# A change to a kernel

A Trainium2 kernel in raw Bass. Each change is traced through the code before it is run; then its result is given, and at the end why.

## The inputs

From the reference program:

~~~python
kernel_name = 'mk_gnn_resnorm_d1_gnn_r32_19520d'
_drawn_inputs = setup_inputs
def setup_inputs(seed: int=0):
    np.random.seed(seed)
    _w = jnp.asarray
    def _rec_inputs():
        import jax
        import jax.numpy as jnp
        _gk = jax.random.key(seed)
        x = -0.0008691 + 1 * jax.random.normal(jax.random.fold_in(_gk, 1), (3125, 64), jnp.float32)
        _s = jax.random.randint(jax.random.fold_in(_gk, 2), (25000,), 0, 3125, jnp.int32)
        _d = jax.random.randint(jax.random.fold_in(_gk, 3), (25000,), 0, 3125, jnp.int32)
        _loop = jnp.arange(3125, dtype=jnp.int32)
        src = jnp.concatenate([_s, _d, _loop])
        dst = jnp.concatenate([_d, _s, _loop])
        _o = jnp.argsort(dst, stable=True)
        src = src[_o]
        dst = dst[_o]
        edge_attr_8 = -0.000153872 + 1.00011 * jax.random.normal(jax.random.fold_in(_gk, 12), (53125, 8), jnp.float32)
        return (x, src, dst, edge_attr_8)
    x, src, dst, edge_attr_8 = _rec_inputs()
    def _L0_gnn_setup():
        import jax, jax.numpy as jnp
        import numpy as np
        N_NODES = 625
        N_EDGES = 31250
        C = 64
        H = 64
        N_BASIS = 8
        key = jax.random.key(seed)
        ks = jax.random.split(key, 10)
        def glorot(k, shape):
            fan_in, fan_out = (shape[0], shape[1])
            lim = np.sqrt(6.0 / (fan_in + fan_out)).astype(np.float32)
            return jax.random.uniform(k, shape, jnp.float32, -lim, lim)
        return {'p': jax.random.normal(ks[0], (N_NODES, C), jnp.float32), 'idx_i': jax.random.randint(ks[1], (N_EDGES,), 0, N_NODES), 'idx_j': jax.random.randint(ks[2], (N_EDGES,), 0, N_NODES), 'basis': jax.random.normal(ks[3], (N_EDGES, N_BASIS), jnp.float32), 'pp_W': glorot(ks[4], (C, C)), 'pp_b': jnp.zeros((C,), jnp.float32), 'pi_W1': glorot(ks[5], (2 * C, H)), 'pi_b1': jnp.zeros((H,), jnp.float32), 'pi_W2': glorot(ks[6], (H, H * N_BASIS)), 'ii_W': glorot(ks[7], (H, C)), 'ii_b': jnp.zeros((C,), jnp.float32)}
    _L0_gnn_all = _L0_gnn_setup()
    _L0_gnn_in = {k: v for k, v in _L0_gnn_all.items() if k in ('pp_W', 'pp_b', 'pi_W1', 'pi_b1', 'pi_W2', 'ii_W', 'ii_b')}
    del _L0_gnn_all
    return {'x': x, 'src': src, 'dst': dst, 'edge_attr_8': edge_attr_8, 'L0_gnn_pp_W': _L0_gnn_in['pp_W'], 'L0_gnn_pp_b': _L0_gnn_in['pp_b'], 'L0_gnn_pi_W1': _L0_gnn_in['pi_W1'], 'L0_gnn_pi_b1': _L0_gnn_in['pi_b1'], 'L0_gnn_pi_W2': _L0_gnn_in['pi_W2'], 'L0_gnn_ii_W': _L0_gnn_in['ii_W'], 'L0_gnn_ii_b': _L0_gnn_in['ii_b']}
def setup_inputs(seed=0):
    import zlib
    import numpy as np
    out = dict(_drawn_inputs(seed))
    spreads = {'L0_gnn_pp_b': (0.0, 0.1), 'L0_gnn_pi_b1': (0.0, 0.1), 'L0_gnn_ii_b': (0.0, 0.1)}
    factors = {}
    for name, (base, spread) in spreads.items():
        noise = np.random.default_rng([zlib.crc32(name.encode()), seed]).standard_normal(out[name].shape)
        drawn = base * np.exp(spread * noise) if base else spread * noise
        out[name] = jnp.asarray(drawn.astype(out[name].dtype))
    for name, factor in factors.items():
        out[name] = (out[name] * factor).astype(out[name].dtype)
    return out
~~~

## The kernel

This version passes the check below. Parts that the changes do not touch are left out, as marked.

~~~python
import concourse.bass as bass
from concourse import mybir
from contextlib import ExitStack
F32 = mybir.dt.float32
F16 = mybir.dt.float16
BF16 = mybir.dt.bfloat16
I32 = mybir.dt.int32
U32 = mybir.dt.uint32
ALU = mybir.AluOpType
ACT = mybir.ActivationFunctionType
AX = mybir.AxisListType
def gnn_residual_norm_kernel(nc, x, src, dst, basis, pp_w, pp_b, pi_w1, pi_b1, pi_w2, ii_w, ii_b, out):
    P = 128
    N, C = x.shape
    E = src.shape[0]
    NB = basis.shape[1]
    H = ii_w.shape[0]
    TG = 4
    DVE_TILE = 1
    TA = TG - 1
    TP = 2 * TG
    EP = P * TP
    PAIRS = -(-E // EP)
    GROUPS = 2 * PAIRS
    TILES = GROUPS * TG
    LAST = E - (PAIRS - 1) * EP
    LFULL, LREST = LAST // TP, LAST % TP
    assert PAIRS >= 4 and LFULL and LREST and C == H == 64
    HALF = (N + 1) // 2 + 1
    REST = N - HALF
    SB_COLS = HALF // 4
    assert HALF % 4 == 0 and SB_COLS <= 512
    BLK = -(-HALF // P)
    FULL = HALF // BLK
    HTAIL = (HALF - FULL * BLK, REST - FULL * BLK)
    USED = FULL + 1
    assert all(0 < n < BLK for n in HTAIL) and 96 <= FULL < P
    TABLE_CHUNKS = ((0, 8), (8, BLK))
    assert max(HTAIL) <= 8 and REST // BLK == FULL
    SPRAY = FULL // 16 * 16
    CHUNKS = [(lo, min(lo + 4, BLK)) for lo in range(0, BLK, 4)]
    b_parts_table = nc.dram_tensor("b_parts_table", (N + P, 2 * H), F16, kind="Internal").ap()
    a_table = nc.dram_tensor("a_table", (N, H), F32, kind="Internal").ap()
    b_table = nc.dram_tensor("b_table", (N + 1, H), F32, kind="Internal").ap()
    beyond_table = nc.dram_tensor("beyond_table", (PAIRS * EP,), F16, kind="Internal").ap()
    ctx = ExitStack()
    with ctx:
        def sb(name, shape, dt=F32):
            return ctx.enter_context(nc.sbuf_tensor(name, shape, dt))
        def sem(name):
            return ctx.enter_context(nc.semaphore(name))
        bank = [ctx.enter_context(nc.psum_tensor(f"bank{i}", [P, 512], F32)) for i in range(8)]
# ... lines 53 to 55 left out
        BASE = 256
        WIN = TG * P // 2
        index = sb("index", [P, 3, TILES], I32)
# ... lines 59 to 61 left out
        basis_sb = sb("basis_sb", [P, TILES, NB])
        x_sb = sb("x_sb", [P, 2, BLK, C])
# ... lines 64 to 68 left out
        iib_row = sb("iib_row", [P, C])
        iiw_sb = sb("iiw_sb", [H, C])
        ident = sb("ident", [P, P])
        node_i = sb("node_i", [P, HALF], I32)
        node_row = sb("node_row", [P, HALF], F16)
# ... lines 74 to 76 left out
        ab_sb = sb("ab_sb", [P, 2, 2, BLK, H])
# ... lines 78 to 82 left out
        src_f = sb("src_f", [P, TILES])
        upper = sb("upper", [P, TILES])
        valid = sb("valid", [P, TILES])
        dst_f = sb("dst_f", [P, TILES])
        base_row = sb("base_row", [1, PAIRS])
        beyond = sb("beyond", [P, TILES], F16)
# ... lines 89 to 92 left out
        flags = sb("flags", [1, GROUPS], I32)
        ones = sb("ones", [P, P])
        b_parts = sb("b_parts", [P, 2, BLK, 2, H], F16)
        place = sb("place", [P, TILES, 3])
# ... lines 97 to 106 left out
        prod = sb("prod", [P, 2, TG, NB + 1, C])
# ... lines 108 to 115 left out
        x_sum = sb("x_sum", [P, 2, BLK])
        xc = sb("xc", [P, 2, BLK, C])
        centre = sb("centre", [P, P])
        mean_of = sb("mean_of", [P, P])
        var = sb("var", [P, 2, BLK])
        std = sb("std", [P, 2, BLK])
        rstd = sb("rstd", [P, 2, BLK])
        eps = sb("eps", [P, 1])
        root_eps = sb("root_eps", [P, 1])
        s_index = sem("s_index")
        s_basis = sem("s_basis")
        s_iib = sem("s_iib")
        s_x = sem("s_x")
# ... lines 129 to 134 left out
        s_iota = sem("s_iota")
# ... lines 136 to 138 left out
        s_xc = sem("s_xc")
        s_p1 = sem("s_p1")
        s_th = sem("s_th")
        s_a_ps = sem("s_a_ps")
        s_b_ps = sem("s_b_ps")
        s_a = sem("s_a")
        s_b = sem("s_b")
        s_w2t = sem("s_w2t")
        s_w2c = sem("s_w2c")
        s_v = sem("s_v")
        s_vc = sem("s_vc")
        s_a_table = sem("s_a_table")
        s_b_table = sem("s_b_table")
        s_b_parts = sem("s_b_parts")
        s_b_parts_table = sem("s_b_parts_table")
        s_zeros = sem("s_zeros")
        s_edge_i = sem("s_edge_i")
        s_base = sem("s_base")
        s_beyond = sem("s_beyond")
        s_beyond_table = sem("s_beyond_table")
        s_outside = sem("s_outside")
        s_flags = sem("s_flags")
        extra = sem("extra")
# ... lines 162 to 165 left out
        windowed = sem("windowed")
# ... lines 167 to 188 left out
        s_centre = sem("s_centre")
# ... lines 190 to 194 left out
        stored = sem("stored")
        block = ctx.enter_context(nc.Block())
        def by_partition(t):
            return [t[h * HALF:h * HALF + FULL * BLK, :].rearrange("(p j) c -> p j c", j=BLK) for h in range(2)]
        def last_nodes(t, h):
            lo = h * HALF + FULL * BLK
            return t[lo:lo + HTAIL[h], :].rearrange("(o j) c -> o j c", o=1)
        first_x = x[0:USED * BLK, :].rearrange("(p j) c -> p j c", j=BLK)
        second_x = by_partition(x)[1]
        def write_table(eng, table, rows_of, h, ready, done):
            for lo, hi in TABLE_CHUNKS:
                eng.wait_ge(ready, (hi + 3) // 4)
                eng.dma_start(by_partition(table)[h][:, lo:hi, :], rows_of[0:FULL, h, lo:hi, :]).then_inc(done, 16)
                if lo == 0:
                    eng.dma_start(last_nodes(table, h), rows_of[FULL:USED, h, 0:HTAIL[h], :]).then_inc(done, 16)
        N_TABLE = 16 * 2 * (len(TABLE_CHUNKS) + 1)
        b_parts_rows = b_parts[:, :, :, :, :].rearrange("p h j a k -> p h j (a k)")
        @block.sync
        def _(sp):
            sp.dma_start(x_sb[0:SPRAY, 0, :, :], first_x[0:SPRAY, :, :]).then_inc(s_x, 16)
            sp.dma_start(x_sb[0:SPRAY, 1, :, :], second_x[0:SPRAY, :, :]).then_inc(s_x, 16)
            sp.dma_start(x_sb[SPRAY:USED, 0, :, :], first_x[SPRAY:USED, :, :]).then_inc(s_x, 16)
            sp.wait_ge(s_pre, 1)
            whole = (PAIRS - 1) * EP
            for i, v in ((2, dst), (0, src)):
                sp.dma_start(index[:, i, 0:TILES - TP].rearrange("p (q t) -> p q t", t=TP),
                             v[0:whole].rearrange("(q p t) -> p q t", p=P, t=TP)).then_inc(s_index, 16)
                sp.dma_start(index[0:LFULL, i, TILES - TP:TILES],
                             v[whole:E - LREST].rearrange("(p t) -> p t", t=TP)).then_inc(s_index, 16)
                sp.dma_start(index[LFULL:LFULL + 1, i, TILES - TP:TILES - TP + LREST],
                             v[E - LREST:E].rearrange("(p t) -> p t", p=1)).then_inc(s_index, 16)
            def load_beyond(i):
                sp.dma_start(win_beyond[:, :], beyond_table[bass.ds(i * EP, EP)].rearrange("(o e) -> o e", o=1).to_broadcast([P, EP])
                             ).then_inc(win_beyond_loaded, 16)
            def load_rows(i):
                first = sp.value_load(index[0:1, 2, bass.ds(TP * i, 1)], min_val=0, max_val=N - 1)
                sp.dma_start(win_rows[:, :, :].rearrange("p a k -> p (a k)"), b_parts_table[bass.ds(first, P), :]
                             ).then_inc(win_rows_loaded, 16)
            sp.wait_ge(s_beyond, 1)
            table = beyond_table.rearrange("(q p t) -> p q t", p=P, t=TP)
            by_pair = beyond[:, :].rearrange("p (q t) -> p q t", t=TP)
            sp.dma_start(table[:, 0:2, :], by_pair[:, 0:2, :]).then_inc(s_beyond_table, 16)
            sp.dma_start(table[:, 2:PAIRS, :], by_pair[:, 2:PAIRS, :]).then_inc(s_beyond_table, 16)
            write_table(sp, a_table, ab_sb[:, 0], 0, s_a, s_a_table)
            sp.wait_ge(s_beyond_table, 32)
            load_beyond(0)
            for h in range(2):
                write_table(sp, b_parts_table, b_parts_rows, h, s_b_parts, s_b_parts_table)
            sp.wait_ge(s_zeros, 1)
            sp.dma_start(b_parts_table[N:N + P, :], zeros[:, 0:2 * H].bitcast(F16)).then_inc(s_b_parts_table, 16)
            sp.dma_start(b_table[N:N + 1, :], zeros[0:1, 0:2 * H].bitcast(F32)).then_inc(s_b_table, 16)
            sp.dma_start(basis_sb[:, 0:TILES - TP, :].rearrange("p (q t) b -> p q (t b)", t=TP),
                         basis[0:whole, :].rearrange("(q p t) b -> p q (t b)", p=P, t=TP)).then_inc(s_basis, 16)
            sp.dma_start(basis_sb[0:LFULL, TILES - TP:TILES, :],
                         basis[whole:E - LREST, :].rearrange("(p t) b -> p t b", t=TP)).then_inc(s_basis, 16)
            sp.dma_start(basis_sb[LFULL:LFULL + 1, TILES - TP:TILES - TP + LREST, :],
                         basis[E - LREST:E, :].rearrange("(p t) b -> p t b", p=1)).then_inc(s_basis, 16)
            sp.wait_ge(s_index, 16 * 6)
            sp.wait_ge(s_b_parts_table, N_TABLE + 16)
            load_rows(0)
            write_table(sp, b_table, ab_sb[:, 1], 0, s_b, s_b_table)
            def load_window(i):
                sp.wait_ge(win_hot_ready, i)
                load_beyond(i)
                sp.wait_ge(windowed, 2 * i)
                load_rows(i)
            with sp.Fori(1, PAIRS) as i:
                load_window(i)
            for q, (lo, hi) in enumerate(CHUNKS):
                sp.wait_ge(normed, q + 1)
                for h, whole in enumerate(by_partition(out)):
                    sp.dma_start(whole[:, lo:hi, :], y[0:FULL, h, lo:hi, :]).then_inc(stored, 16)
                    if lo == 0:
                        sp.dma_start(last_nodes(out, h), y[FULL:USED, h, 0:HTAIL[h], :]).then_inc(stored, 16)
            sp.wait_ge(stored, 16 * (2 * len(CHUNKS) + 2))
        @block.gpsimd
        def _(pool):
            pool.memset(w_diag[:, :, :], 0.0)
            pool.memset(w1_diag[:, :, :, :], 0.0).then_inc(s_wclear, 1)
# ... lines 274 to 281 left out
            def fetch(slot, i, done, **how):
                for t in range(TG):
                    pool.indirect_dma_start(
                        rows[:, slot, t, :], None, (a_table, b_table)[i][:, :],
                        bass.IndirectOffsetOnAxis(stage[:, slot, i, t:t + 1].bitcast(U32), 0), **how
                    ).then_inc(done, 16)
            def gather(g, pair, slot, first):
                pool.wait_ge(staged, g + 1)
                if not first:
                    pool.wait_ge(h_added, g - 1)
                pool.sem_inc(pool_turns, 1)
                fetch(slot, 0, gathered[slot])
                outside_here = pool.value_load(flags[0:1, bass.ds(g, 1)], min_val=0, max_val=P * TG)
                with pool.If(outside_here > 0):
                    pool.wait_ge(gathered[slot], TG * 16 * (pair + 1))
                    pool.sem_inc(pool_turns, 1)
                    fetch(slot, 1, extra, compute_op=ALU.add)
                    pool.reg_add(extra_due, extra_due, TG * 16)
                    pool.wait_ge(extra, extra_due)
                pool.sem_inc(rows_whole, 1)
# ... lines 302 to 316 left out
            pool.reg_mov(extra_due, 0)
            pool.wait_ge(s_flags, 1)
            pool.wait_ge(s_a_table, N_TABLE)
            pool.wait_ge(s_b_table, N_TABLE + 16)
            gather(0, 0, 0, True)
            gather(1, 0, 1, True)
            gather(2, 1, 0, False)
# ... lines 324 to 336 left out
        def _(dve):
            v = nc.vector
            step = [0]
            def chain(inst):
                step[0] += 1
                inst.then_inc(s_dve, 1)
                dve.wait_ge(s_dve, step[0])
            v.memset(index[:, :, TILES - TP:TILES], 0)
            v.memset(basis_sb[:, TILES - TP:TILES, :], 0.0).then_inc(s_pre, 1)
            v.memset(zeros[:, :], 0.0).then_inc(s_zeros, 1)
            v.memset(ones[:, :], 1.0)
            v.memset(eps[:, :], 1e-5)
            v.memset(agg[:, HALF:USED * BLK], 0.0)
            dve.wait_ge(s_x, 16 * 6)
            for lo, hi in CHUNKS:
                v.tensor_copy(x_pairs[0:USED, lo:hi, :, :].rearrange("p j h c -> p h j c"), x_sb[0:USED, :, lo:hi, :]).then_inc(s_pairs, 1)
            dve.wait_ge(s_ident, 2)
            v.tensor_copy(ident16[:, :], ident[:, :])
            dve.wait_ge(s_index, 16 * 6)
            v.tensor_copy(base_row[:, :], index[0:1, 2, 0:TILES:TP]).then_inc(s_base, 1)
            chain(v.tensor_copy(dst_f[:, :], index[:, 2, :]))
            for b, (lo, hi) in enumerate(CHUNKS):
                dve.wait_ge(s_xt, b + 1)
                v.tensor_copy(x_turned[:, lo * USED:hi * USED], bank[b][:, 0:(hi - lo) * USED]).then_inc(s_xc, 1)
            dve.wait_ge(s_edge_i, 2)
            v.tensor_scalar(valid[:, :], edge_i[:, :], float(E), None, ALU.is_lt)
            v.tensor_tensor(beyond[:, :].rearrange("p (q t) -> p q t", t=TP),
                                  dst_f[:, :].rearrange("p (q t) -> p q t", t=TP),
                                  bank[3][:, BASE:BASE + PAIRS].unsqueeze(2).to_broadcast([P, PAIRS, TP]), ALU.subtract
                                  ).then_inc(s_beyond, 1)
# ... lines 367 to 375 left out
                            op=ALU.add).then_inc(s_outside, 1)
            chain(v.tensor_tensor(from_n[:, :], from_n[:, :], inside[:, :], ALU.mult))
            chain(v.tensor_tensor(index[:, 1, :], from_n[:, :], dst_f[:, :], ALU.add))
            def stage_index(g, slot):
                v.tensor_copy(stage[:, slot, :, :], index[:, 0:2, bass.ds(TG * g, TG)]).then_inc(staged, 1)
            stage_index(0, 0)
            stage_index(1, 1)
            def window_one_hot(i, first):
                dve.wait_ge(win_beyond_loaded, 16 * (i + 1))
                if not first:
                    dve.wait_ge(windowed, 2 * i)
                v.tensor_scalar(win_hot[:, :, :].rearrange("n p t -> n (p t)"), win_beyond[:, :], lane[:, 0:1], None,
                                ALU.is_equal).then_inc(win_hot_ready, 1)
            dve.wait_ge(s_w1, 16 * 3)
            for q, (lo, hi) in enumerate(CHUNKS):
                dve.wait_ge(s_a_ps, q + 1)
                v.tensor_tensor(ab_sb[0:USED, 0, :, lo:hi, :],
                                bank[q][0:USED, 0:(hi - lo) * P].rearrange("p (j h c) -> p h j c", h=2, c=H),
                                b1_row[0:USED, :, :].unsqueeze(2).to_broadcast([USED, 2, hi - lo, H]), ALU.add).then_inc(s_a, 1)
            window_one_hot(0, True)
            v.tensor_copy(flags[:, :], bank[3][0:1, BASE:BASE + GROUPS]).then_inc(s_flags, 1)
            for q, (lo, hi) in enumerate(CHUNKS):
                dve.wait_ge(s_b, q + 1)
                v.tensor_tensor(b_parts[0:USED, :, lo:hi, 1, :], ab_sb[0:USED, 1, :, lo:hi, :], b_parts[0:USED, :, lo:hi, 0, :],
                                ALU.subtract).then_inc(s_b_parts, 1)
            dve.wait_ge(s_w2t, 1)
            v.tensor_copy(w2_turned[:, :, :, :],
                          bank[4][0:H, :].rearrange("j (b k) -> j b k", k=H).unsqueeze(2).to_broadcast([H, NB, 2, H])
                          ).then_inc(s_w2c, 1)
            dve.wait_ge(s_v, 1)
            chain(v.tensor_copy(v_f[:, :], bank[5][:, :]))
            chain(v.tensor_copy(v_parts[:, 0, :], v_f[:, :]))
            v.tensor_tensor(v_parts[:, 1, :], v_f[:, :], v_parts[:, 0, :], ALU.subtract).then_inc(s_vc, 1)
            dve.wait_ge(s_iota, 1)
            v.tensor_copy(node_row[:, :], node_i[:, :])
            chain(v.tensor_copy(src_f[:, :], index[:, 0, :]))
            chain(v.tensor_scalar(upper[:, :], src_f[:, :], float(HALF), None, ALU.is_ge))
            v.scalar_tensor_tensor(out=place[:, :, 0], in0=upper[:, :], scalar=-float(HALF), in1=src_f[:, :],
                                   op0=ALU.mult, op1=ALU.add)
            chain(v.tensor_tensor(place[:, :, 2], upper[:, :], valid[:, :], ALU.mult))
            chain(v.tensor_tensor(place[:, :, 1], valid[:, :], place[:, :, 2], ALU.subtract))
            chain(v.memset(mean_of[:, :], 0.0))
            for h in range(2):
                last = v.memset(mean_of[64 * h:64 * h + 64, C * h:C * h + C], 1.0 / C)
            chain(last)
            v.tensor_tensor(centre[:, :], ident[:, :], mean_of[:, :], ALU.subtract).then_inc(s_centre, 1)
            chain(v.tensor_reduce(x_sum[0:USED, :, :], x_sb[0:USED, :, :, :], axis=AX.X, op=ALU.add))
            chain(v.scalar_tensor_tensor(out=xc[0:USED, :, :, :].rearrange("p h j c -> p (h j) c"),
                                         in0=x_sum[0:USED, :, :].rearrange("p h j -> p (h j)").unsqueeze(2).to_broadcast([USED, 2 * BLK, C]),
                                         scalar=-1.0 / C, in1=x_sb[0:USED, :, :, :].rearrange("p h j c -> p (h j) c"),
                                         op0=ALU.mult, op1=ALU.add))
            chain(v.tensor_scalar(xc[0:USED, :, :, :], xc[0:USED, :, :, :], 2.0, None, ALU.mult))
            dve.wait_ge(s_basis, 16 * 3)
            dve.wait_ge(s_iib, 16)
            chain(v.tensor_copy(prod[:, :, :, NB, :].rearrange("p s t c -> p (s t) c"),
                                iib_row[:, :].unsqueeze(1).to_broadcast([P, 2 * TG, C])))
            def take_h(g, pair, slot, stage_next):
                dve.wait_ge(gathered[slot], TG * 16 * (pair + 1))
                dve.wait_ge(rows_whole, g + 1)
                if stage_next:
                    stage_index(g + 2, slot)
                dve.wait_ge(windowed, g + 1)
                v.tensor_tensor(h_sb[:, slot, :, :], rows[:, slot, :, :],
                                turn_ps[slot][:, WIN:WIN + TG * H].rearrange("p (t k) -> p t k", k=H),
                                ALU.add).then_inc(h_added, 1)
                v.tensor_copy(basis_g[:, slot, :, :], basis_sb[:, bass.ds(TG * g, TG), :])
                dve.wait_ge(h_added, g + 1)
                v.tensor_copy(h_parts[:, slot, :, 0, :], h_sb[:, slot, :, :]).then_inc(h_high, 1)
                dve.wait_ge(h_high, g + 1)
                v.tensor_tensor(h_parts[:, slot, :, 1, :], h_sb[:, slot, :, :], h_parts[:, slot, :, 0, :],
                                ALU.subtract).then_inc(h_ready, 1)
            def products(g, slot):
                dve.wait_ge(hv_ready, TG * g + DVE_TILE + 1)
                v.tensor_tensor(prod[:, slot, DVE_TILE, 0:NB, :],
                                hv_ps[DVE_TILE % 2][:, :].rearrange("p (b c) -> p b c", c=C),
                                basis_g[:, slot, DVE_TILE, :].unsqueeze(2).to_broadcast([P, NB, C]),
                                ALU.mult).then_inc(dve_products, 1)
            def sum_products(g, slot):
                dve.wait_ge(act_products, TA * (g + 1))
                dve.wait_ge(dve_products, g + 1)
                v.tensor_reduce(z_sb[:, slot, :, :], prod[:, slot, :, :, :].rearrange("p t b c -> p t c b"),
                                axis=AX.X, op=ALU.add).then_inc(z_ready, 1)
            def one_hots(g, slot, first):
                if not first:
                    dve.wait_ge(parts_ready, g - 1)
                v.tensor_copy(place_g[:, slot, :, :], place[:, bass.ds(TG * g, TG), :]).then_inc(placed, 1)
                dve.wait_ge(placed, g + 1)
                if not first:
                    dve.wait_ge(scattered, TG * (g - 1))
                for t in range(TG):
                    v.tensor_scalar(onehot[:, slot, t, :], node_row[:, :], place_g[:, slot, t, 0:1], None,
                                    ALU.is_equal).then_inc(onehot_ready, 1)
            def group(g, pair, slot, first, more=True):
                take_h(g, pair, slot, more)
                if slot == 1 and more:
                    window_one_hot(pair + 1, False)
                sum_products(g - 1, 1 - slot)
                products(g, slot)
                one_hots(g - 1, 1 - slot, first)
            take_h(0, 0, 0, True)
            products(0, 0)
            for g in (1, 2, 3):
                group(g, g // 2, g % 2, g < 3)
            with dve.Fori(2, PAIRS - 1) as i:
                for slot in range(2):
                    group(2 * i + slot, i, slot, False)
            for g in (GROUPS - 2, GROUPS - 1):
                group(g, PAIRS - 1, g % 2, False, more=False)
            sum_products(GROUPS - 1, 1)
            one_hots(GROUPS - 1, 1, False)
            for b in (0, 2):
                dve.wait_ge(sums_done, b + 1)
                v.tensor_copy(agg[:, b * SB_COLS:(b + 1) * SB_COLS], sums_ps[b][:, 0:SB_COLS]).then_inc(agg_ready, 1)
            for q, (lo, hi) in enumerate(CHUNKS):
# ... lines 490 to 504 left out
        def _(act):
            a = nc.scalar
            act.dma_start(x_sb[SPRAY:FULL, 1, :, :], second_x[SPRAY:FULL, :, :]).then_inc(s_x, 16)
            act.dma_start(x_sb[FULL:USED, 1, 0:HTAIL[1], :], last_nodes(x, 1)).then_inc(s_x, 16)
            act.dma_start(x_sb[FULL:USED, 1, HTAIL[1]:BLK, :], x[0:BLK - HTAIL[1], :].rearrange("(o j) c -> o j c", o=1)).then_inc(s_x, 16)
            act.wait_ge(s_wclear, 1)
            for h in range(2):
                part = slice(64 * h, 64 * h + 64)
                act.dma_start(w_diag[part, h, :], pp_w[:, :]).then_inc(s_w, 16)
# ... lines 514 to 525 left out
            for q, (lo, hi) in enumerate(CHUNKS):
                act.wait_ge(s_b_ps, q + 1)
                b_ps = bank[4 + q][0:USED, 0:(hi - lo) * P].rearrange("p (j h c) -> p h j c", h=2, c=H)
                a.activation(ab_sb[0:USED, 1, :, lo:hi, :], b_ps, ACT.Copy)
                a.activation(b_parts[0:USED, :, lo:hi, 0, :], b_ps, ACT.Copy).then_inc(s_b, 1)
            write_table(act, b_table, ab_sb[:, 1], 1, s_b, s_b_table)
            act.dma_start(iib_row[:, :], ii_b.rearrange("(o c) -> o c", o=1).to_broadcast([P, C])).then_inc(s_iib, 16)
            def copy_h(g, slot):
                act.wait_ge(h_transposed, g + 1)
                a.activation(h_turned[:, slot, :, :], turn_ps[slot][:, 0:TG * P // 2].bitcast(F16).rearrange("p (t e) -> p t e", e=P),
                             ACT.Copy).then_inc(h_copied, 1)
            def products(g, slot, t):
                act.wait_ge(hv_ready, TG * g + t + 1)
                for b in range(NB):
                    last = a.activation(prod[:, slot, t, b, :], hv_ps[t % 2][:, b * C:(b + 1) * C], ACT.Copy,
                                        scale=basis_g[:, slot, t, b:b + 1])
                last.then_inc(act_products, 1)
            def messages(g, slot, first):
                act.wait_ge(z_ready, g + 1)
                if not first:
                    act.wait_ge(parts_ready, g - 1)
                a.activation(msg[:, slot, :, :], z_sb[:, slot, :, :], ACT.Tanh)
                a.activation(split[:, slot, :, 0, :], z_sb[:, slot, :, :], ACT.Tanh).then_inc(activated, 1)
            def group(g, slot, first_messages, back=True):
                copy_h(g, slot)
                for t in range(TG):
                    if t != DVE_TILE:
                        products(g, slot, t)
                    if t == 0 and back:
                        messages(g - 1, 1 - slot, first_messages)
# ... lines 556 to 574 left out
        def _(pe):
            m = nc.tensor
            pe.wait_ge(s_ident, 2)
            for j in range(BLK):
                if j % 4 == 0:
                    pe.wait_ge(s_pairs, j // 4 + 1)
                last = m.transpose(bank[j // 4][:, (j % 4) * USED:(j % 4 + 1) * USED],
                                   x_pairs[0:USED, j, :, :].rearrange("p h c -> p (h c)"), ident[0:USED, 0:USED])
                if j == BLK - 1:
                    pe.wait_ge(s_base, 1)
                    last = m.matmul(bank[3][:, BASE:BASE + PAIRS], ones[0:1, :], base_row[:, :], start=True, stop=True)
                if j % 4 == 3 or j == BLK - 1:
                    last.then_inc(s_xt, 1)
            pe.wait_ge(s_w, 16 * 4)
            for b, (lo, hi) in enumerate(CHUNKS):
                pe.wait_ge(s_xc, b + 1)
                m.matmul(bank[4 + b][:, 0:(hi - lo) * USED], w_diag[:, :, :].rearrange("p h c -> p (h c)"),
                         x_turned[:, lo * USED:hi * USED], start=True, stop=True).then_inc(s_p1, 1)
            pe.wait_ge(s_w1, 16 * 3)
            for i, ready in enumerate((s_a_ps, s_b_ps)):
                for j in range(BLK):
                    pe.wait_ge(s_th, j // 4 + 1 if i == 0 else len(CHUNKS))
# ... lines 597 to 605 left out
            pe.wait_ge(s_w2, 16 * 2)
            pe.wait_ge(s_a, len(CHUNKS))
            pe.wait_ge(s_b, len(CHUNKS))
            pe.wait_ge(s_flags, 1)
            w2_b = w2_sb[:, :].rearrange("k (j b) -> k b j", b=NB)
            for b in range(NB):
                last = m.transpose(bank[4][0:H, b * H:(b + 1) * H], w2_b[:, b, :], ident[0:H, 0:H])
# ... lines 613 to 622 left out
            def transpose_h(g, slot):
                pe.wait_ge(h_ready, g + 1)
                for t in range(TG):
                    last = m.transpose(turn_ps[slot][:, t * P // 2:(t + 1) * P // 2].bitcast(F16),
                                       h_parts[:, slot, t, :, :].rearrange("p a k -> p (a k)"), ident16[:, :])
                last.then_inc(h_transposed, 1)
# ... lines 629 to 654 left out
            def window_rows(g, pair, slot):
                pe.wait_ge(win_hot_ready, pair + 1)
                pe.wait_ge(win_rows_loaded, 16 * (pair + 1))
                for t in range(TG):
                    for part in range(2):
                        last = m.matmul(turn_ps[slot][:, WIN + t * H:WIN + (t + 1) * H], win_hot[:, :, TG * slot + t],
                                        win_rows[:, part, :], start=(part == 0), stop=(part == 1))
                last.then_inc(windowed, 1)
            def group(g, pair, slot, first=False, back=True, more=True):
                transpose_h(g, slot)
                for t in range(TG):
                    if back and t != 1:
                        scatter_tile(g - 2, slot, max(t - 1, 0))
                    times_v(g, slot, t, first)
                    if t == 1 and more:
                        window_rows(g + 1, pair + slot, 1 - slot)
                if back:
                    scatter_tile(g - 2, slot, TG - 1)
# ... lines 673 to 692 left out
_INS = ['x', 'src', 'dst', 'edge_attr_8', 'L0_gnn_pp_W', 'L0_gnn_pp_b', 'L0_gnn_pi_W1', 'L0_gnn_pi_b1',
        'L0_gnn_pi_W2', 'L0_gnn_ii_W', 'L0_gnn_ii_b']
def kernel(**inputs):
# ... lines 696 to 701 left out
    for name in _INS:
        a = _np.ascontiguousarray(inputs[name])
        arrays[f"in_{name}_dram"] = a
        args.append(nc.dram_tensor(f"in_{name}_dram", a.shape, _mybir.dt.from_np(a.dtype), kind="ExternalInput").ap())
    shape = inputs['x'].shape
    args.append(nc.dram_tensor("out_0_dram", tuple(shape), _mybir.dt.float32, kind="ExternalOutput").ap())
# ... lines 708 to 711 left out
~~~

## The check

Each version is built for the chip and then run in the instruction-level simulator with its race detector on. The run must end, and the outputs must be finite and agree with the reference within bounds. A version can fail by a data race, a semaphore race, a deadlock, NaN or inf, wrong values, a read of memory that it has not written, or a refusal by the build. The simulator fills memory that was never written with NaN and refuses most reads of bytes that still belong to an earlier tile.

## Change 1, to the kernel above

~~~diff
--- before.py
+++ after.py
@@ -24,6 +24,7 @@
     GROUPS = 2 * PAIRS
     TILES = GROUPS * TG
     LAST = E - (PAIRS - 1) * EP
+    EARLY = 2
     LFULL, LREST = LAST // TP, LAST % TP
     assert PAIRS >= 4 and LFULL and LREST and C == H == 64
     HALF = (N + 1) // 2 + 1
@@ -122,7 +123,9 @@
         rstd = sb("rstd", [P, 2, BLK])
         eps = sb("eps", [P, 1])
         root_eps = sb("root_eps", [P, 1])
-        s_index = sem("s_index")
+        s_dst = sem("s_dst")
+        s_src = sem("s_src")
+        s_first_basis = sem("s_first_basis")
         s_basis = sem("s_basis")
         s_iib = sem("s_iib")
         s_x = sem("s_x")
@@ -142,6 +145,7 @@
         s_a_ps = sem("s_a_ps")
         s_b_ps = sem("s_b_ps")
         s_a = sem("s_a")
+        s_b_high = sem("s_b_high")
         s_b = sem("s_b")
         s_w2t = sem("s_w2t")
         s_w2c = sem("s_w2c")
@@ -154,7 +158,10 @@
         s_zeros = sem("s_zeros")
         s_edge_i = sem("s_edge_i")
         s_base = sem("s_base")
+        s_base_ps = sem("s_base_ps")
+        s_eps = sem("s_eps")
         s_beyond = sem("s_beyond")
+        s_first_beyond = sem("s_first_beyond")
         s_beyond_table = sem("s_beyond_table")
         s_outside = sem("s_outside")
         s_flags = sem("s_flags")
@@ -216,13 +223,16 @@
             sp.dma_start(x_sb[SPRAY:USED, 0, :, :], first_x[SPRAY:USED, :, :]).then_inc(s_x, 16)
             sp.wait_ge(s_pre, 1)
             whole = (PAIRS - 1) * EP
-            for i, v in ((2, dst), (0, src)):
+            for i, v, done in ((2, dst, s_dst), (0, src, s_src)):
                 sp.dma_start(index[:, i, 0:TILES - TP].rearrange("p (q t) -> p q t", t=TP),
-                             v[0:whole].rearrange("(q p t) -> p q t", p=P, t=TP)).then_inc(s_index, 16)
+                             v[0:whole].rearrange("(q p t) -> p q t", p=P, t=TP)).then_inc(done, 16)
                 sp.dma_start(index[0:LFULL, i, TILES - TP:TILES],
-                             v[whole:E - LREST].rearrange("(p t) -> p t", t=TP)).then_inc(s_index, 16)
+                             v[whole:E - LREST].rearrange("(p t) -> p t", t=TP)).then_inc(done, 16)
                 sp.dma_start(index[LFULL:LFULL + 1, i, TILES - TP:TILES - TP + LREST],
-                             v[E - LREST:E].rearrange("(p t) -> p t", p=1)).then_inc(s_index, 16)
+                             v[E - LREST:E].rearrange("(p t) -> p t", p=1)).then_inc(done, 16)
+            by_pair = basis_sb[:, :, :].rearrange("p (q t) b -> p q (t b)", t=TP)
+            basis_by_pair = basis[0:whole, :].rearrange("(q p t) b -> p q (t b)", p=P, t=TP)
+            sp.dma_start(by_pair[:, 0:EARLY, :], basis_by_pair[:, 0:EARLY, :]).then_inc(s_first_basis, 16)
             def load_beyond(i):
                 sp.dma_start(win_beyond[:, :], beyond_table[bass.ds(i * EP, EP)].rearrange("(o e) -> o e", o=1).to_broadcast([P, EP])
                              ).then_inc(win_beyond_loaded, 16)
@@ -232,24 +242,18 @@
                              ).then_inc(win_rows_loaded, 16)
             sp.wait_ge(s_beyond, 1)
             table = beyond_table.rearrange("(q p t) -> p q t", p=P, t=TP)
-            by_pair = beyond[:, :].rearrange("p (q t) -> p q t", t=TP)
-            sp.dma_start(table[:, 0:2, :], by_pair[:, 0:2, :]).then_inc(s_beyond_table, 16)
-            sp.dma_start(table[:, 2:PAIRS, :], by_pair[:, 2:PAIRS, :]).then_inc(s_beyond_table, 16)
+            beyond_by_pair = beyond[:, :].rearrange("p (q t) -> p q t", t=TP)
+            sp.dma_start(table[:, 0:EARLY, :], beyond_by_pair[:, 0:EARLY, :]).then_inc(s_first_beyond, 16)
+            sp.dma_start(table[:, EARLY:PAIRS, :], beyond_by_pair[:, EARLY:PAIRS, :]).then_inc(s_beyond_table, 16)
             write_table(sp, a_table, ab_sb[:, 0], 0, s_a, s_a_table)
-            sp.wait_ge(s_beyond_table, 32)
+            sp.wait_ge(s_first_beyond, 16)
             load_beyond(0)
             for h in range(2):
                 write_table(sp, b_parts_table, b_parts_rows, h, s_b_parts, s_b_parts_table)
             sp.wait_ge(s_zeros, 1)
             sp.dma_start(b_parts_table[N:N + P, :], zeros[:, 0:2 * H].bitcast(F16)).then_inc(s_b_parts_table, 16)
             sp.dma_start(b_table[N:N + 1, :], zeros[0:1, 0:2 * H].bitcast(F32)).then_inc(s_b_table, 16)
-            sp.dma_start(basis_sb[:, 0:TILES - TP, :].rearrange("p (q t) b -> p q (t b)", t=TP),
-                         basis[0:whole, :].rearrange("(q p t) b -> p q (t b)", p=P, t=TP)).then_inc(s_basis, 16)
-            sp.dma_start(basis_sb[0:LFULL, TILES - TP:TILES, :],
-                         basis[whole:E - LREST, :].rearrange("(p t) b -> p t b", t=TP)).then_inc(s_basis, 16)
-            sp.dma_start(basis_sb[LFULL:LFULL + 1, TILES - TP:TILES - TP + LREST, :],
-                         basis[E - LREST:E, :].rearrange("(p t) b -> p t b", p=1)).then_inc(s_basis, 16)
-            sp.wait_ge(s_index, 16 * 6)
+            sp.wait_ge(s_dst, 16 * 3)
             sp.wait_ge(s_b_parts_table, N_TABLE + 16)
             load_rows(0)
             write_table(sp, b_table, ab_sb[:, 1], 0, s_b, s_b_table)
@@ -258,15 +262,27 @@
                 load_beyond(i)
                 sp.wait_ge(windowed, 2 * i)
                 load_rows(i)
-            with sp.Fori(1, PAIRS) as i:
+            cuts = [EARLY + (PAIRS - 1 - EARLY) * n // 3 for n in range(4)]
+            for n, (lo, hi) in enumerate(zip(cuts, cuts[1:])):
+                if n:
+                    sp.wait_ge(windowed, n)
+                sp.dma_start(by_pair[:, lo:hi, :], basis_by_pair[:, lo:hi, :]).then_inc(s_basis, 16)
+            sp.dma_start(basis_sb[0:LFULL, TILES - TP:TILES, :],
+                         basis[whole:E - LREST, :].rearrange("(p t) b -> p t b", t=TP)).then_inc(s_basis, 16)
+            sp.dma_start(basis_sb[LFULL:LFULL + 1, TILES - TP:TILES - TP + LREST, :],
+                         basis[E - LREST:E, :].rearrange("(p t) b -> p t b", p=1)).then_inc(s_basis, 16)
+            load_window(1)
+            sp.wait_ge(s_beyond_table, 16)
+            with sp.Fori(2, PAIRS) as i:
                 load_window(i)
             for q, (lo, hi) in enumerate(CHUNKS):
                 sp.wait_ge(normed, q + 1)
-                for h, whole in enumerate(by_partition(out)):
-                    sp.dma_start(whole[:, lo:hi, :], y[0:FULL, h, lo:hi, :]).then_inc(stored, 16)
+                for h, rows_out in enumerate(by_partition(out)):
+                    sp.dma_start(rows_out[:, lo:hi, :], y[0:FULL, h, lo:hi, :]).then_inc(stored, 16)
                     if lo == 0:
                         sp.dma_start(last_nodes(out, h), y[FULL:USED, h, 0:HTAIL[h], :]).then_inc(stored, 16)
             sp.wait_ge(stored, 16 * (2 * len(CHUNKS) + 2))
+            sp.wait_ge(s_b_table, N_TABLE + 16)
         @block.gpsimd
         def _(pool):
             pool.memset(w_diag[:, :, :], 0.0)
@@ -294,6 +310,7 @@
                 outside_here = pool.value_load(flags[0:1, bass.ds(g, 1)], min_val=0, max_val=P * TG)
                 with pool.If(outside_here > 0):
                     pool.wait_ge(gathered[slot], TG * 16 * (pair + 1))
+                    pool.wait_ge(s_b_table, N_TABLE + 16)
                     pool.sem_inc(pool_turns, 1)
                     fetch(slot, 1, extra, compute_op=ALU.add)
                     pool.reg_add(extra_due, extra_due, TG * 16)
@@ -317,7 +334,6 @@
             pool.reg_mov(extra_due, 0)
             pool.wait_ge(s_flags, 1)
             pool.wait_ge(s_a_table, N_TABLE)
-            pool.wait_ge(s_b_table, N_TABLE + 16)
             gather(0, 0, 0, True)
             gather(1, 0, 1, True)
             gather(2, 1, 0, False)
@@ -341,25 +357,26 @@
                 step[0] += 1
                 inst.then_inc(s_dve, 1)
                 dve.wait_ge(s_dve, step[0])
+            v.memset(eps[:, :], 1e-5).then_inc(s_eps, 1)
             v.memset(index[:, :, TILES - TP:TILES], 0)
             v.memset(basis_sb[:, TILES - TP:TILES, :], 0.0).then_inc(s_pre, 1)
             v.memset(zeros[:, :], 0.0).then_inc(s_zeros, 1)
             v.memset(ones[:, :], 1.0)
-            v.memset(eps[:, :], 1e-5)
             v.memset(agg[:, HALF:USED * BLK], 0.0)
             dve.wait_ge(s_x, 16 * 6)
             for lo, hi in CHUNKS:
                 v.tensor_copy(x_pairs[0:USED, lo:hi, :, :].rearrange("p j h c -> p h j c"), x_sb[0:USED, :, lo:hi, :]).then_inc(s_pairs, 1)
             dve.wait_ge(s_ident, 2)
             v.tensor_copy(ident16[:, :], ident[:, :])
-            dve.wait_ge(s_index, 16 * 6)
-            v.tensor_copy(base_row[:, :], index[0:1, 2, 0:TILES:TP]).then_inc(s_base, 1)
-            chain(v.tensor_copy(dst_f[:, :], index[:, 2, :]))
             for b, (lo, hi) in enumerate(CHUNKS):
                 dve.wait_ge(s_xt, b + 1)
                 v.tensor_copy(x_turned[:, lo * USED:hi * USED], bank[b][:, 0:(hi - lo) * USED]).then_inc(s_xc, 1)
+            dve.wait_ge(s_dst, 16 * 3)
+            v.tensor_copy(base_row[:, :], index[0:1, 2, 0:TILES:TP]).then_inc(s_base, 1)
+            chain(v.tensor_copy(dst_f[:, :], index[:, 2, :]))
             dve.wait_ge(s_edge_i, 2)
             v.tensor_scalar(valid[:, :], edge_i[:, :], float(E), None, ALU.is_lt)
+            dve.wait_ge(s_base_ps, 1)
             v.tensor_tensor(beyond[:, :].rearrange("p (q t) -> p q t", t=TP),
                                   dst_f[:, :].rearrange("p (q t) -> p q t", t=TP),
                                   bank[3][:, BASE:BASE + PAIRS].unsqueeze(2).to_broadcast([P, PAIRS, TP]), ALU.subtract
@@ -376,6 +393,7 @@
                             op=ALU.add).then_inc(s_outside, 1)
             chain(v.tensor_tensor(from_n[:, :], from_n[:, :], inside[:, :], ALU.mult))
             chain(v.tensor_tensor(index[:, 1, :], from_n[:, :], dst_f[:, :], ALU.add))
+            dve.wait_ge(s_src, 16 * 3)
             def stage_index(g, slot):
                 v.tensor_copy(stage[:, slot, :, :], index[:, 0:2, bass.ds(TG * g, TG)]).then_inc(staged, 1)
             stage_index(0, 0)
@@ -392,12 +410,13 @@
                 v.tensor_tensor(ab_sb[0:USED, 0, :, lo:hi, :],
                                 bank[q][0:USED, 0:(hi - lo) * P].rearrange("p (j h c) -> p h j c", h=2, c=H),
                                 b1_row[0:USED, :, :].unsqueeze(2).to_broadcast([USED, 2, hi - lo, H]), ALU.add).then_inc(s_a, 1)
+            v.tensor_copy(flags[:, :], bank[3][0:1, BASE:BASE + GROUPS]).then_inc(s_flags, 1)
+            for q, (lo, hi) in enumerate(CHUNKS):
+                dve.wait_ge(s_b_high, q + 1)
+                v.tensor_tensor(b_parts[0:USED, :, lo:hi, 1, :],
+                                bank[4 + q][0:USED, 0:(hi - lo) * P].rearrange("p (j h c) -> p h j c", h=2, c=H),
+                                b_parts[0:USED, :, lo:hi, 0, :], ALU.subtract).then_inc(s_b_parts, 1)
             window_one_hot(0, True)
-            v.tensor_copy(flags[:, :], bank[3][0:1, BASE:BASE + GROUPS]).then_inc(s_flags, 1)
-            for q, (lo, hi) in enumerate(CHUNKS):
-                dve.wait_ge(s_b, q + 1)
-                v.tensor_tensor(b_parts[0:USED, :, lo:hi, 1, :], ab_sb[0:USED, 1, :, lo:hi, :], b_parts[0:USED, :, lo:hi, 0, :],
-                                ALU.subtract).then_inc(s_b_parts, 1)
             dve.wait_ge(s_w2t, 1)
             v.tensor_copy(w2_turned[:, :, :, :],
                           bank[4][0:H, :].rearrange("j (b k) -> j b k", k=H).unsqueeze(2).to_broadcast([H, NB, 2, H])
@@ -406,29 +425,6 @@
             chain(v.tensor_copy(v_f[:, :], bank[5][:, :]))
             chain(v.tensor_copy(v_parts[:, 0, :], v_f[:, :]))
             v.tensor_tensor(v_parts[:, 1, :], v_f[:, :], v_parts[:, 0, :], ALU.subtract).then_inc(s_vc, 1)
-            dve.wait_ge(s_iota, 1)
-            v.tensor_copy(node_row[:, :], node_i[:, :])
-            chain(v.tensor_copy(src_f[:, :], index[:, 0, :]))
-            chain(v.tensor_scalar(upper[:, :], src_f[:, :], float(HALF), None, ALU.is_ge))
-            v.scalar_tensor_tensor(out=place[:, :, 0], in0=upper[:, :], scalar=-float(HALF), in1=src_f[:, :],
-                                   op0=ALU.mult, op1=ALU.add)
-            chain(v.tensor_tensor(place[:, :, 2], upper[:, :], valid[:, :], ALU.mult))
-            chain(v.tensor_tensor(place[:, :, 1], valid[:, :], place[:, :, 2], ALU.subtract))
-            chain(v.memset(mean_of[:, :], 0.0))
-            for h in range(2):
-                last = v.memset(mean_of[64 * h:64 * h + 64, C * h:C * h + C], 1.0 / C)
-            chain(last)
-            v.tensor_tensor(centre[:, :], ident[:, :], mean_of[:, :], ALU.subtract).then_inc(s_centre, 1)
-            chain(v.tensor_reduce(x_sum[0:USED, :, :], x_sb[0:USED, :, :, :], axis=AX.X, op=ALU.add))
-            chain(v.scalar_tensor_tensor(out=xc[0:USED, :, :, :].rearrange("p h j c -> p (h j) c"),
-                                         in0=x_sum[0:USED, :, :].rearrange("p h j -> p (h j)").unsqueeze(2).to_broadcast([USED, 2 * BLK, C]),
-                                         scalar=-1.0 / C, in1=x_sb[0:USED, :, :, :].rearrange("p h j c -> p (h j) c"),
-                                         op0=ALU.mult, op1=ALU.add))
-            chain(v.tensor_scalar(xc[0:USED, :, :, :], xc[0:USED, :, :, :], 2.0, None, ALU.mult))
-            dve.wait_ge(s_basis, 16 * 3)
-            dve.wait_ge(s_iib, 16)
-            chain(v.tensor_copy(prod[:, :, :, NB, :].rearrange("p s t c -> p (s t) c"),
-                                iib_row[:, :].unsqueeze(1).to_broadcast([P, 2 * TG, C])))
             def take_h(g, pair, slot, stage_next):
                 dve.wait_ge(gathered[slot], TG * 16 * (pair + 1))
                 dve.wait_ge(rows_whole, g + 1)
@@ -472,10 +468,23 @@
                 sum_products(g - 1, 1 - slot)
                 products(g, slot)
                 one_hots(g - 1, 1 - slot, first)
+            dve.wait_ge(s_first_basis, 16)
             take_h(0, 0, 0, True)
+            dve.wait_ge(s_iota, 1)
+            v.tensor_copy(node_row[:, :], node_i[:, :])
+            chain(v.tensor_copy(src_f[:, :], index[:, 0, :]))
+            chain(v.tensor_scalar(upper[:, :], src_f[:, :], float(HALF), None, ALU.is_ge))
+            v.scalar_tensor_tensor(out=place[:, :, 0], in0=upper[:, :], scalar=-float(HALF), in1=src_f[:, :],
+                                   op0=ALU.mult, op1=ALU.add)
+            chain(v.tensor_tensor(place[:, :, 2], upper[:, :], valid[:, :], ALU.mult))
+            chain(v.tensor_tensor(place[:, :, 1], valid[:, :], place[:, :, 2], ALU.subtract))
+            dve.wait_ge(s_iib, 16)
+            chain(v.tensor_copy(prod[:, :, :, NB, :].rearrange("p s t c -> p (s t) c"),
+                                iib_row[:, :].unsqueeze(1).to_broadcast([P, 2 * TG, C])))
             products(0, 0)
             for g in (1, 2, 3):
                 group(g, g // 2, g % 2, g < 3)
+            dve.wait_ge(s_basis, 16 * 5)
             with dve.Fori(2, PAIRS - 1) as i:
                 for slot in range(2):
                     group(2 * i + slot, i, slot, False)
@@ -483,6 +492,17 @@
                 group(g, PAIRS - 1, g % 2, False, more=False)
             sum_products(GROUPS - 1, 1)
             one_hots(GROUPS - 1, 1, False)
+            chain(v.memset(mean_of[:, :], 0.0))
+            for h in range(2):
+                last = v.memset(mean_of[64 * h:64 * h + 64, C * h:C * h + C], 1.0 / C)
+            chain(last)
+            v.tensor_tensor(centre[:, :], ident[:, :], mean_of[:, :], ALU.subtract).then_inc(s_centre, 1)
+            chain(v.tensor_reduce(x_sum[0:USED, :, :], x_sb[0:USED, :, :, :], axis=AX.X, op=ALU.add))
+            chain(v.scalar_tensor_tensor(out=xc[0:USED, :, :, :].rearrange("p h j c -> p (h j) c"),
+                                         in0=x_sum[0:USED, :, :].rearrange("p h j -> p (h j)").unsqueeze(2).to_broadcast([USED, 2 * BLK, C]),
+                                         scalar=-1.0 / C, in1=x_sb[0:USED, :, :, :].rearrange("p h j c -> p (h j) c"),
+                                         op0=ALU.mult, op1=ALU.add))
+            chain(v.tensor_scalar(xc[0:USED, :, :, :], xc[0:USED, :, :, :], 2.0, None, ALU.mult))
             for b in (0, 2):
                 dve.wait_ge(sums_done, b + 1)
                 v.tensor_copy(agg[:, b * SB_COLS:(b + 1) * SB_COLS], sums_ps[b][:, 0:SB_COLS]).then_inc(agg_ready, 1)
@@ -507,6 +527,8 @@
             act.dma_start(x_sb[SPRAY:FULL, 1, :, :], second_x[SPRAY:FULL, :, :]).then_inc(s_x, 16)
             act.dma_start(x_sb[FULL:USED, 1, 0:HTAIL[1], :], last_nodes(x, 1)).then_inc(s_x, 16)
             act.dma_start(x_sb[FULL:USED, 1, HTAIL[1]:BLK, :], x[0:BLK - HTAIL[1], :].rearrange("(o j) c -> o j c", o=1)).then_inc(s_x, 16)
+            act.wait_ge(s_eps, 1)
+            a.activation(root_eps[:, :], eps[:, :], ACT.Tanh)
             act.wait_ge(s_wclear, 1)
             for h in range(2):
                 part = slice(64 * h, 64 * h + 64)
@@ -526,8 +548,11 @@
             for q, (lo, hi) in enumerate(CHUNKS):
                 act.wait_ge(s_b_ps, q + 1)
                 b_ps = bank[4 + q][0:USED, 0:(hi - lo) * P].rearrange("p (j h c) -> p h j c", h=2, c=H)
-                a.activation(ab_sb[0:USED, 1, :, lo:hi, :], b_ps, ACT.Copy)
-                a.activation(b_parts[0:USED, :, lo:hi, 0, :], b_ps, ACT.Copy).then_inc(s_b, 1)
+                a.activation(b_parts[0:USED, :, lo:hi, 0, :], b_ps, ACT.Copy).then_inc(s_b_high, 1)
+            for q, (lo, hi) in enumerate(CHUNKS):
+                b_ps = bank[4 + q][0:USED, 0:(hi - lo) * P].rearrange("p (j h c) -> p h j c", h=2, c=H)
+                act.wait_ge(s_b_parts, q + 1)
+                a.activation(ab_sb[0:USED, 1, :, lo:hi, :], b_ps, ACT.Copy).then_inc(s_b, 1)
             write_table(act, b_table, ab_sb[:, 1], 1, s_b, s_b_table)
             act.dma_start(iib_row[:, :], ii_b.rearrange("(o c) -> o c", o=1).to_broadcast([P, C])).then_inc(s_iib, 16)
             def copy_h(g, slot):
@@ -580,9 +605,6 @@
                     pe.wait_ge(s_pairs, j // 4 + 1)
                 last = m.transpose(bank[j // 4][:, (j % 4) * USED:(j % 4 + 1) * USED],
                                    x_pairs[0:USED, j, :, :].rearrange("p h c -> p (h c)"), ident[0:USED, 0:USED])
-                if j == BLK - 1:
-                    pe.wait_ge(s_base, 1)
-                    last = m.matmul(bank[3][:, BASE:BASE + PAIRS], ones[0:1, :], base_row[:, :], start=True, stop=True)
                 if j % 4 == 3 or j == BLK - 1:
                     last.then_inc(s_xt, 1)
             pe.wait_ge(s_w, 16 * 4)
@@ -590,6 +612,10 @@
                 pe.wait_ge(s_xc, b + 1)
                 m.matmul(bank[4 + b][:, 0:(hi - lo) * USED], w_diag[:, :, :].rearrange("p h c -> p (h c)"),
                          x_turned[:, lo * USED:hi * USED], start=True, stop=True).then_inc(s_p1, 1)
+                if b == 1:
+                    pe.wait_ge(s_base, 1)
+                    pe.wait_ge(s_xc, len(CHUNKS))
+                    m.matmul(bank[3][:, BASE:BASE + PAIRS], ones[0:1, :], base_row[:, :], start=True, stop=True).then_inc(s_base_ps, 1)
             pe.wait_ge(s_w1, 16 * 3)
             for i, ready in enumerate((s_a_ps, s_b_ps)):
                 for j in range(BLK):
~~~

### Trace

1. Hunks in order.
 - EARLY = 2.
 - `s_index` splits into `s_dst` and `s_src`; new `s_first_basis`, `s_b_high`, `s_base_ps`, `s_eps`, `s_first_beyond`.
 - SP: the basis load is cut into an early part, three middle parts and two tails; `beyond_table` gets two semaphores; `load_window(1)` is peeled; a final wait on `s_b_table` is added.
 - Pool: the `s_b_table` wait moves inside the If.
 - DVE: `eps` goes first; `base_row`/`dst_f` follow the `x_turned` copies; waits on `s_base_ps` and `s_src` are added; `b_parts` low half reads banks 4–7; `window_one_hot(0)` comes later; the place, iib and node_row work follows `take_h(0)`; the mean/centre/xc work follows the loop.
 - ACT: early Tanh into `root_eps`; the bank copies become two passes.
 - PE: the base matmul moves into the p1 loop.

2. Sizes: N = 3125, E = 53125, EP = 1024, PAIRS = 52, GROUPS = 104, TILES = 416, LAST = 901, LFULL = 112, LREST = 5, HALF = 1564, BLK = 13, FULL = 120, USED = 121, four CHUNKS, N_TABLE = 96.

3. Index loads. Does each reader wait for its own row? Three DMAs each raise `s_dst` and `s_src` to 48, the full total. `base_row`, `dst_f` and SP's `value_load(index[0:1, 2, ...])` read row 2 after `s_dst` 48. `stage_index` and `src_f` read row 0 after `dve.wait_ge(s_src, 16 * 3)`. Row 1 is written from `from_n` and `dst_f` under chain. The lines computing `from_n` are partly left out; the printed reads close.

4. Basis parts. `cuts` = 2 + 49n//3 gives 2, 18, 34, 51. The middle DMAs cover pairs 2–17, 18–33 and 34–50, ending at tile 408 = TILES-TP; the tails cover 408 to 415. That makes five DMAs and 80, equal to `16 * 5`. The early part covers tiles 0–15. `take_h` for g = 0..3 reads tiles 4g to 4g+3, at most 15, after `s_first_basis` 16. g = 4 comes after 80, and g = 103 reads 412–415, loaded or zeroed under `s_pre`. Later loads touch other bytes than those being read.

5. Could SP's `wait_ge(windowed, n)` hang? At n = 2 SP needs window_rows(0) and (1). Both use pair 0: `win_hot_ready` 1, raised by DVE after SP's `load_beyond(0)`, and `win_rows_loaded` 16, from a load SP issued earlier. window_rows(1) sits in PE group 0 after `times_v` at t = 1, which needs `h_ready` 1, thus `take_h(0)`: gathered rows, `windowed` 1 and the early basis. None needs the later basis. DVE's next need, `window_one_hot(1)`, wants `win_beyond_loaded` 32 from `load_window(1)`, which SP reaches once `windowed` is 2. `times_v` itself is left out; its hv buffers are drained by ACT and by DVE `products(0, 0)`, which waits only for `s_iota` and `s_iib`. DVE reaches `s_basis` 80 after group 3; SP has issued all five DMAs before `load_window(1)`. No cycle.

6. `beyond_table`. `load_beyond(0)` and `load_beyond(1)` read elements 0–2047, the first DMA's pairs 0 and 1, after `s_first_beyond` 16. Pairs 2–51 are read in the Fori after `s_beyond_table` 16. Each semaphore has one DMA, so the Trainium skill's warning about two DMAs sharing a count does not bite.

7. Window reuse. `load_window(1)` waits `win_hot_ready` 1 before overwriting `win_beyond` and `windowed` 2 before overwriting `win_rows`. The Fori from 2 keeps the same counts.

8. `b_table`. SP writes 3 DMAs plus the zero row, ACT 3: 7 × 16 = 112 = N_TABLE + 16. Pool waits for 112 before `fetch(slot, 1, ...)`, its only read; a run with no outside edges reads none, and SP's last wait covers completion. Does the wait stall Pool for ever? SP and ACT writes wait only on `s_b`, which depends on nothing from gathers.

9. ACT two passes over banks 4–7. ACT writes the fp16 high half, then `s_b_high` q+1; DVE subtracts after it and raises `s_b_parts`; ACT rereads the bank for `ab_sb` after `s_b_parts` q+1. Per bank the accesses run ACT, DVE, ACT, so there is no same-bank collision of the kind the Trainium skill's PSUM page warns of. DVE has one PSUM input and one SBUF input, which that page allows. PE overwrites bank 4 only after `s_b` 4, which follows all four `s_b_parts`. DVE reaches the subtraction after `flags`, which needs `s_a_ps`, raised before `s_b_ps`. It is free of cycles.

10. `b_parts` DMA: `s_b_parts` 2 or 4 implies both halves, since the low half waited for the high one. `load_rows(0)` waits for 112, six writes plus zeros.

11. The base matmul in bank 3. After b = 1, PE waits `s_base` and `s_xc` 4. DVE does all four `x_turned` copies before `base_row`, needing only `s_xt` 4, raised by transposes earlier on PE. At `s_xc` 4 DVE has finished reading bank 3 columns 0–120, so start=True on columns 256–307 neither collides nor loses data. DVE reads them after `s_base_ps` 1. `ones` is memset well before `base_row` on the same queue; `s_base` follows both.

12. Does the later bank 3 write by the a matmul at j = 12 meet DVE's `beyond` read? `s_th` 4 now follows p1 b = 2, 3, which come after the base matmul, but not after the `beyond` read. The printed PE lines there stop at 597–605. The earlier version had the same pair: its `beyond` read also followed `s_xc` 4, which permits p1 and tanh. Any ordering has to be in the left-out lines, beside the flags matmul that needs `s_outside`; they are not altered. It stays open by a little.

13. `window_one_hot(0)` after `b_parts`: `load_beyond(0)` precedes the SP b_parts writes and needs only `s_a` and `s_first_beyond`. `window_one_hot(0)` simply comes later on DVE.

14. Moved DVE work. `place`, `node_row` and the bias row of `prod` are finished by chains before `products(0, 0)`; their first reads are one_hots(0) and sum_products(0) inside group 1. The unchained `place[:, :, 0]` and `node_row` writes are followed by chained instructions on the FIFO queue. The bias row (index NB) does not overlap ACT's products. `chain` counts stay sequential, with no chain inside the Fori.

15. `centre` and `xc` come after the loop. Would a consumer wait for `s_centre` before the loop ends and stall? The PE and tail lines that wait are left out; `agg` and `sums_ps` are finished after the loop and the normalisation uses them. Printed loop functions do not wait on it. Nothing printed contradicts that.

16. `root_eps` Tanh reads `eps` after `s_eps` 1, raised by DVE's first instruction. Its later write is in left-out ACT code; ACT is FIFO and many completed handshakes lie between. Input is finite.

17. Weighing. Counts 48, 80, 112 and 16 agree with their issuers, and no wait cycle was found. The riskiest new access is the base matmul into bank 3, closed by `pe.wait_ge(s_xc, len(CHUNKS))` and `dve.wait_ge(s_base_ps, 1)`. Residual doubt lies in the left-out lines around bank 3 and `s_centre`. The forecast is a pass.

Verdict before the run: it passes the check (chance of passing: 82 in 100).

### Result

The version passed the check.

## Why change 1 passed

A near version failed with a data race:

~~~text
PsumBankConflict: PSUM bank conflict (core 0): DVE READ(bank4) and the earlier Activation READ(bank4) both use PSUM bank 4, partitions 0-31, and nothing orders them: the earlier instruction is Activation instruction #25 and engine DVE is only synchronized with Activation instructions through #21.
Prior Instruction I-1110 : ACT Activation out=[dt.float32@ab_sb_set+1664:[[3328, 121], [832, 2], [1, 256]]] in=[dt.float32@bank4_set:[[512, 121], [64, 2], [128, 4], [1, 64]], 0, 1, 0] func=ActivationFunctionType.Copy  update:S[s_b]++1
[cut]
~~~

From that version to this one:

~~~diff
--- before.py
+++ after.py
@@ -283,4 +283,5 @@
                         sp.dma_start(last_nodes(out, h), y[FULL:USED, h, 0:HTAIL[h], :]).then_inc(stored, 16)
             sp.wait_ge(stored, 16 * (2 * len(CHUNKS) + 2))
+            sp.wait_ge(s_b_table, N_TABLE + 16)
         @block.gpsimd
         def _(pool):
@@ -551,4 +552,5 @@
             for q, (lo, hi) in enumerate(CHUNKS):
                 b_ps = bank[4 + q][0:USED, 0:(hi - lo) * P].rearrange("p (j h c) -> p h j c", h=2, c=H)
+                act.wait_ge(s_b_parts, q + 1)
                 a.activation(ab_sb[0:USED, 1, :, lo:hi, :], b_ps, ACT.Copy).then_inc(s_b, 1)
             write_table(act, b_table, ab_sb[:, 1], 1, s_b, s_b_table)
@@ -631,5 +633,4 @@
             pe.wait_ge(s_a, len(CHUNKS))
             pe.wait_ge(s_b, len(CHUNKS))
-            pe.wait_ge(s_b_parts, len(CHUNKS))
             pe.wait_ge(s_flags, 1)
             w2_b = w2_sb[:, :].rearrange("k (j b) -> k b j", b=NB)
~~~

The easiest place to break was PSUM banks 4 to 7, whose b values two engines now read. ACT copies a bank into `b_parts[0:USED, :, lo:hi, 0, :]` and raises `s_b_high`; DVE waits `dve.wait_ge(s_b_high, q + 1)` and reads the same bank for the low half; ACT then reads it again into `ab_sb`. The line that keeps it right is `act.wait_ge(s_b_parts, q + 1)`, standing before that second ACT read: `s_b_parts` is raised by DVE's subtraction, so per bank the order is ACT, DVE, ACT.

The near version lacks that wait. Its message names DVE's READ of bank4 and the earlier ACT Copy into `ab_sb`, which updates `s_b`, with nothing ordering them. `s_b_high` orders DVE only after ACT's first read. The near version's `pe.wait_ge(s_b_parts, len(CHUNKS))` held back PE, not ACT. With the ACT wait, `s_b` at 4 implies `s_b_parts` at 4, so PE's `pe.wait_ge(s_b, len(CHUNKS))` covers DVE's reads too.

The rule comes from the message and from the Trainium skill's PSUM page: two engines on one bank and quadrant collide, reads against reads included. In the earlier kernel DVE took `ab_sb` from SBUF, so only ACT read the b values from these banks.

On a chip. No chip run of this version is shown, and a pass in the simulator leaves that open.

The trace in hindsight. The forecast was right. Step 9 decided it: it walks ACT, DVE, ACT on each bank, names `s_b_parts` q+1 as the guard, and derives that `s_b` 4 follows all four `s_b_parts`.

Two details are too strong, without changing the forecast: step 5 says DVE `products(0, 0)` waits only for `s_iota` and `s_iib`, but its first line also waits for `hv_ready`; step 8 says the `b_table` writes wait only on `s_b`, but the zero row follows `sp.wait_ge(s_zeros, 1)`. Recounted: 48 for `s_dst` and `s_src`, cuts 2, 18, 34, 51, 80 for `s_basis`, 112 for `s_b_table`.

Steps 12 and 15 rested on left-out lines (bank 3 ordering, the waiter on `s_centre`), and step 3 partly on the hidden `from_n` lines; step 5 leaned on the hidden `times_v`. The pass settles these for the simulator only. Step 17 ranked the bank 3 matmul as riskiest; the near version's run puts the fault in step 9's banks instead.

To carry over. When a change lets a second engine read a PSUM bank between two reads of it by another engine, check that a wait orders this read after the first of them and a wait orders the second of them after this read, since reads against reads in one bank and quadrant collide.
